# A change to a kernel

A Trainium2 kernel in raw Bass. Each change is traced through the code before it is run; then its result is given, and at the end why.

## The inputs

From the reference program:

~~~python
kernel_name = 'mk_recurrent_d4_jaxref_r8_28fdd6'
~~~

The reference program's inputs, by name, type and shape:

~~~text
L0_attn_x: float32 [4, 512, 128]
L0_attn_W_in: float32 [384, 128]
L0_attn_conv_w: float32 [192, 4]
L0_attn_conv_b: float32 [192]
L0_attn_W_gates: float32 [384, 192]
L0_attn_b_gates: float32 [384]
L0_attn_forget_base: float32 [192]
L0_attn_W_out: float32 [128, 192]
L0_ffn_weight: float32 [128, 128]
L0_ffn_disha: float32 [64, 128]
L1_attn_ln1_w: float32 [2, 128]
L1_attn_ln2_w: float32 [2, 128]
L1_attn_x_maa: float32 [2, 128]
L1_attn_w_maa: float32 [2, 128]
L1_attn_k_maa: float32 [2, 128]
L1_attn_v_maa: float32 [2, 128]
L1_attn_r_maa: float32 [2, 128]
L1_attn_g_maa: float32 [2, 128]
L1_attn_tm_w1: float32 [2, 128, 160]
L1_attn_tm_w2: float32 [2, 5, 32, 128]
L1_attn_td_w1: float32 [2, 128, 64]
L1_attn_td_w2: float32 [2, 64, 128]
L1_attn_time_decay: float32 [2, 2, 64]
L1_attn_time_first: float32 [2, 2, 64]
L1_attn_Wr: float32 [2, 128, 128]
L1_attn_Wk: float32 [2, 128, 128]
L1_attn_Wv: float32 [2, 128, 128]
L1_attn_Wo: float32 [2, 128, 128]
L1_attn_Wg: float32 [2, 128, 128]
L1_attn_gn_w: float32 [2, 128]
L1_attn_gn_b: float32 [2, 128]
L1_attn_ck_maa: float32 [2, 128]
L1_attn_cr_maa: float32 [2, 128]
L1_attn_cWk: float32 [2, 128, 384]
L1_attn_cWv: float32 [2, 384, 128]
L1_attn_cWr: float32 [2, 128, 128]
L1_attn_ln_out_w: float32 [128]
L1_ffn_Wqkv: float32 [6, 128, 3072]
L1_ffn_q_scale: float32 [6, 64]
L1_ffn_k_scale: float32 [6, 64]
L1_ffn_Wo: float32 [6, 1024, 128]
L1_ffn_ln_g: float32 [6, 128]
L1_ffn_ln_b: float32 [6, 128]
L1_ffn_W1: float32 [6, 128, 682]
L1_ffn_b1: float32 [6, 682]
L1_ffn_W2: float32 [6, 341, 128]
L1_ffn_b2: float32 [6, 128]
L2_attn_Wq: float32 [128, 128]
L2_attn_bq: float32 [128]
L2_attn_Wk: float32 [128, 128]
L2_attn_bk: float32 [128]
L2_attn_Wv: float32 [128, 128]
L2_attn_bv: float32 [128]
L2_attn_Wo: float32 [128, 128]
L2_attn_bo: float32 [128]
L2_ffn_gate_weight: float32 [16, 128]
L2_ffn_e_bias: float32 [16]
L2_ffn_gate_proj: float32 [16, 64, 128]
L2_ffn_up_proj: float32 [16, 64, 128]
L2_ffn_down_proj: float32 [16, 128, 64]
L3_attn_Wkqv: float32 [4, 128, 384]
L3_attn_Wm1: float32 [4, 128, 256]
L3_attn_bm1: float32 [4, 256]
L3_attn_Wm2: float32 [4, 128, 128]
L3_attn_bm2: float32 [4, 128]
L3_attn_gn_g: float32 [4, 128]
L3_attn_gn_b: float32 [4, 128]
L3_attn_Wf1: float32 [4, 128, 256]
L3_attn_bf1: float32 [4, 256]
L3_attn_Wf2: float32 [4, 256, 128]
L3_attn_bf2: float32 [4, 128]
L3_attn_ln_g: float32 [4, 128]
L3_attn_ln_b: float32 [4, 128]
L3_ffn_router_prob: float32 [4, 256, 4]
L3_ffn_norm_w: float32 [128]
L3_ffn_norm_b: float32 [128]
L3_ffn_q_w: float32 [128, 128]
L3_ffn_q_b: float32 [128]
L3_ffn_k_w: float32 [128, 128]
L3_ffn_k_b: float32 [128]
L3_ffn_v_w: float32 [128, 128]
L3_ffn_v_b: float32 [128]
L3_ffn_o_w: float32 [128, 128]
L3_ffn_o_b: float32 [128]
~~~

## The kernel

This version passes the check below. Parts that the changes do not touch are left out, as marked.

~~~python
from contextlib import ExitStack, contextmanager
import numpy as np
import concourse.bass as bass
from concourse import mybir
F32 = mybir.dt.float32
ALU = mybir.AluOpType
ACT = mybir.ActivationFunctionType
AX = mybir.AxisListType
P = 128
BATCH = 4
SEQ = 512
TOK = BATCH * SEQ
# ... lines 13 to 22 left out
HC = 96
# ... lines 24 to 26 left out
RAISED = 1
# ... lines 28 to 53 left out
def layer_norm(nc, m, src, dst, gamma=None, beta=None, tag="ln", mean=None, refine=True):
    ps, cen, sq, step = m.psum, m.slab(NSLAB - 1), m.slab(NSLAB - 2), m.slab(NSLAB - 3)
    mean = m.mean if mean is None else mean
    with phase(nc, f"{tag}_mean {tag}_centred {tag}_squared {tag}_var {tag}_std {tag}_own {tag}_normed") as (
# ... lines 58 to 66 left out
        def _(act):
# ... lines 68 to 70 left out
            for b in range(BATCH):
                act.wait_ge(var_ready, b + 1)
                nc.scalar.activation(sq[:, cols(b)], ps[:, 4 + b, :], ACT.Sqrt, bias=m.tiny[:, 0:1]).then_inc(std_ready, 1)
            if beta is not None:
                for b in range(BATCH):
                    act.wait_ge(normed, b + 1)
                    nc.scalar.activation(dst[:, cols(b)], cen[:, cols(b)], ACT.Identity, bias=beta)
# ... lines 78 to 114 left out
        self.slabs = ctx.enter_context(nc.sbuf_tensor("slabs", [P, NSLAB * TOK], F32))
# ... lines 116 to 126 left out
    def slab(self, i, n=1):
        return self.slabs[:, i * TOK:(i + n) * TOK]
# ... lines 129 to 135 left out
def block0(nc, m, ins, x):
# ... lines 137 to 144 left out
    ps = m.psum
# ... lines 146 to 202 left out
    with phase(nc, "gates_product gates_done rate_exp rate_ready rate_step alpha_ready alpha_sq beta_ready state_step") as (
# ... lines 204 to 215 left out
        def _(act):
# ... lines 217 to 219 left out
            for k in range(2):
                dst, bias = (forget, "b_forget") if k == 0 else (inp, "b_inp")
                for n, (c, b) in enumerate(units):
# ... lines 223 to 225 left out
                    nc.scalar.activation(dst[0:HC, c, cols(b)], ps[0:HC, n, :], ACT.Tanh, scale=0.5,
                                         bias=halved[0:HC, 2 * k + c:2 * k + c + 1]).then_inc(gates_done, 1)
            for n, (c, b) in enumerate(units):
                act.wait_ge(gates_done, n + 1)
                nc.scalar.activation(forget[0:HC, c, cols(b)], forget[0:HC, c, cols(b)], ACT.Tanh,
                                     scale=rate[0:HC, c:c + 1], bias=rate[0:HC, c:c + 1]).then_inc(alpha_ready, 1)
            for n, (c, b) in enumerate(units):
                act.wait_ge(alpha_sq, n + 1)
                nc.scalar.activation(beta[0:HC, c, cols(b)], beta[0:HC, c, cols(b)], ACT.Sqrt,
                                     bias=m.tiny[0:HC, 1:2]).then_inc(beta_ready, 1)
# ... lines 236 to 299 left out
def local_transformer(nc, m, ins, xn, g_out):
# ... lines 301 to 323 left out
    with nc.Fori(0, 6) as layer:
        with phase(nc, "layer_loaded tables_scaled") as (block, layer_loaded, tables_scaled):
# ... lines 326 to 329 left out
            def _(act):
                act.wait_ge(layer_loaded, 16)
                for k in range(4):
                    nc.scalar.activation(scaled[:, k, :], tables[:, k, :], ACT.Copy, scale=w("scales", k, 1))
# ... lines 334 to 341 left out
def local_attention(nc, m, w, tables, hA, hB):
    ps = m.psum
# ... lines 344 to 347 left out
    probs = [m.slab(16)[:, 512 * n:512 * n + 512].rearrange("p (h k) -> p h k", h=2) for n in range(2)]
# ... lines 349 to 354 left out
    scores = [m.slab(19)[:, 1024 + 320 * n:1344 + 320 * n].rearrange("p (h k) -> p h k", h=2) for n in range(2)]
# ... lines 356 to 373 left out
    with phase(nc, "ones_ready xs_ready mask_ready qk_product squared norm2_product norm_ready inv_ready rope_product "
                   "qk_ready v_product v_copied score_product masked negmax_ready exp_done "
# ... lines 376 to 378 left out
            qk_ready, v_product, v_copied, score_product, masked, negmax_ready, exp_done,
            pT_ready, pT_copied, pv_done, ctx_copied, ctxT_ready, ctxT_copied, out_product, resid_done, step, recip_step, dve_passed):
        @block.gpsimd
        def _(pool):
            def tile(b, t2, parity, g):
# ... lines 384 to 386 left out
                for side, (half, start) in enumerate(((slice(0, 64), 1), (slice(64, P), 0))):
                    nc.gpsimd.tensor_copy(xs[parity][half, :], hA[half, bass.ds(b, 1), bass.ds(t0 + start, P)]
                                          .rearrange("p o t -> p (o t)")).then_inc(xs_ready, 1)
                    pool.wait_ge(xs_ready, 2 * g + side + 1 + RAISED)
# ... lines 391 to 410 left out
        def _(pe):
            def tile(b, t2, parity, g):
# ... lines 413 to 439 left out
                def score(n):
                    pe.wait_ge(qk_ready, PAIRS * g + n + 1 + RAISED)
                    if n == 0:
                        pe.wait_ge(rope_product, 4 * g + 4 + RAISED)
                    if n == 1:
                        pe.wait_ge(norm_ready, 2 * g + 2 + RAISED)
                    if n >= 2:
                        pe.wait_ge(masked, PAIRS * g + n - 1 + RAISED)
                    for h in range(2):
                        r = slice(64 * h, 64 * h + 64)
                        q = qk[parity][r, n, 0, :]
                        nc.tensor.matmul(S(n, h)[:, 0:REACH], q, qk[1 - parity][r, n, 1, P - REACH:P], start=True, stop=True)
                        last = nc.tensor.matmul(S(n, h)[:, REACH:160], q, qk[parity][r, n, 1, :], start=True, stop=True)
                    last.then_inc(score_product, 1)
                def turn(n):
                    pe.wait_ge(exp_done, PAIRS * g + n + 1 + RAISED)
                    if n == 0:
                        pe.wait_ge(v_copied, g + 1 + RAISED)
                    if n >= 2:
                        pe.wait_ge(pT_copied, PAIRS * g + n - 1 + RAISED)
                    for h in range(2):
                        for k in range(2):
                            last = nc.tensor.transpose(PT(n)[:, h, k, :], probs[n % 2][:, h, k * P:k * P + P], m.ident)
                    last.then_inc(pT_ready, 1)
# ... lines 464 to 478 left out
                for n in range(PAIRS + 2):
                    if n < PAIRS:
                        score(n)
                    if 1 <= n <= PAIRS:
                        turn(n - 1)
# ... lines 484 to 496 left out
        def _(act):
            def tile(b, t2, parity, g):
# ... lines 499 to 506 left out
                def copy_turned(n):
                    act.wait_ge(pT_ready, PAIRS * g + n + 1 + RAISED)
                    if n >= 2:
                        act.wait_ge(pv_done, PAIRS * g + n - 1 + RAISED)
                    nc.scalar.activation(probsT[n % 2], PT(n), ACT.Copy).then_inc(pT_copied, 1)
                square(0)
                act.wait_ge(v_product, g + 1 + RAISED)
                nc.scalar.activation(v[parity][:, :, 0:64], V, ACT.Copy).then_inc(v_copied, 1)
# ... lines 515 to 517 left out
                for n in range(PAIRS + 1):
                    if n < PAIRS:
# ... lines 520 to 522 left out
                        for h in range(2):
                            last = nc.scalar.activation(probs[n % 2][:, h, 96:256], scores[n % 2][:, h, :], ACT.Exp,
                                                        scale=8.0, bias=small[n % 2][:, 2 + h:3 + h])
                        last.then_inc(exp_done, 1)
                    if n >= 1:
                        copy_turned(n - 1)
                act.wait_ge(ctxT_ready, g + 1 + RAISED)
                nc.scalar.activation(contextT, CT, ACT.Copy).then_inc(ctxT_copied, 1)
            tiles(act, tile)
        @block.vector
        def _(dve):
            def tile(b, t2, parity, g):
                t0 = t2 * 256 + parity * P
                dve.wait_ge(pv_done, PAIRS * g + RAISED)
                def rope(j):
                    dve.wait_ge(squared, 2 * g + j + 1 + RAISED)
                    dve.wait_ge(qk_ready, PAIRS * g + RAISED)
                    for k, out in ((0, qk[parity][:, 4 * j:4 * j + 4, :, :]), (1, rotated[j])):
                        for side in range(2):
                            table = tables[:, 2 * side + k:2 * side + k + 1, bass.ds(t0, P)].broadcast_to([P, 4, P])
                            last = nc.vector.tensor_tensor(out[:, :, side, :], QK[:, :, 2 * side + k, :], table, ALU.mult)
# ... lines 544 to 551 left out
                def mask(n):
                    dve.wait_ge(score_product, PAIRS * g + n + 1 + RAISED)
                    if n >= 2:
                        dve.wait_ge(exp_done, PAIRS * g + n - 1 + RAISED)
# ... lines 556 to 558 left out
                    for h in range(2):
                        last = nc.vector.tensor_tensor_reduce(scores[n % 2][:, h, :], S(n, h),
# ... lines 561 to 604 left out
def gated_feed_forward(nc, m, w, x, resid, out):
    ps = m.psum
# ... lines 607 to 609 left out
    with phase(nc, "up_product gelu_done hidden_ready down_product down_added") as (
# ... lines 611 to 633 left out
        def _(act):
            for n, (b, c) in enumerate(units):
# ... lines 636 to 639 left out
                nc.scalar.activation(gates[0:rows, n % 4, :], ps[0:rows, 2 * (n % 3) + 1, :], ACT.Gelu,
                                     bias=w("b_up", 3 + c, 1, rows)).then_inc(gelu_done, 1)
# ... lines 642 to 698 left out
def token_mix(nc, m, w, y, sx, mixes, mix_last, outs):
    ps = m.psum
# ... lines 701 to 725 left out
    with phase(nc, "shift_product scaled mixed_ready projected done low_product low_done decay_product decay_exp decay_tanh decay_step") as (
# ... lines 727 to 788 left out
        def _(act):
            for n, (f, b) in enumerate(units):
                act.wait_ge(projected, n + 1)
                func = [ACT.Tanh, ACT.Copy, ACT.Copy, ACT.Tanh, ACT.Tanh][f]
# ... lines 793 to 796 left out
            for b in range(BATCH):
                act.wait_ge(decay_product, b + 1)
                nc.scalar.activation(decay[:, cols(b)], ps[:, b, :], ACT.Exp, bias=w("time_decay")).then_inc(decay_exp, 1)
# ... lines 800 to 802 left out
def state_scan(nc, m, w, ins, decay, k, v, r, out):
    ps = m.psum
# ... lines 805 to 815 left out
    with phase(nc, "zeroed selected spread_product fed_ready state_ready read_ready gathered "
# ... lines 817 to 820 left out
        def _(act):
            with act.Fori(0, JOBS // 2) as jj:
                for p in range(2):
# ... lines 824 to 826 left out
                    nc.scalar.activation(pick[p].rearrange("p (h j) -> p h j", h=2), src, ACT.Copy).then_inc(selected, 1)
                    nc.scalar.activation(gather[p], spread[:, bass.ds(63 - j, P)], ACT.Copy).then_inc(selected, 1)
# ... lines 829 to 896 left out
    ps = m.psum
    with phase(nc, "gated wo_product") as (block, gated, wo_product):
        @block.gpsimd
        def _(pool):
            for b in range(BATCH):
                nc.gpsimd.tensor_tensor(out[:, cols(b)], out[:, cols(b)], gate[:, cols(b)], ALU.mult).then_inc(gated, 1)
        @block.tensor
        def _(pe):
            for b in range(BATCH):
                pe.wait_ge(gated, b + 1)
                nc.tensor.matmul(ps[:, b, :], w("Wo"), out[:, cols(b)], start=True, stop=True).then_inc(wo_product, 1)
        @block.vector
        def _(dve):
            for b in range(BATCH):
                dve.wait_ge(wo_product, b + 1)
                nc.vector.scalar_tensor_tensor(out=h[:, cols(b)], in0=ps[:, b, :], scalar=0.5, in1=h[:, cols(b)],
                                               op0=ALU.mult, op1=ALU.add)
def channel_mix(nc, m, w, y, sx, h):
    ps = m.psum
    kx, rx, sig = m.slab(6), m.slab(7), m.slab(8)
    hidden = [m.slab(9 + c) for c in range(3)]
    with phase(nc, "kx_ready rx_ready key_product relu_done hidden_ready receptance_product sig_ready value_product own") as (
            block, kx_ready, rx_ready, key_product, relu_done, hidden_ready, receptance_product, sig_ready, value_product, own):
        @block.vector
        def _(dve):
            for x, maa, ready in ((kx, "ck_maa", kx_ready), (rx, "cr_maa", rx_ready)):
                for b in range(BATCH):
                    nc.vector.scalar_tensor_tensor(out=x[:, cols(b)], in0=sx[:, cols(b)], scalar=w(maa),
                                                   in1=y[:, cols(b)], op0=ALU.mult, op1=ALU.add).then_inc(ready, 1)
            link = Chain(dve, own)
            for b in range(BATCH):
                dve.wait_ge(value_product, b + 1)
                dve.wait_ge(sig_ready, b + 1)
                link(nc.vector.scalar_tensor_tensor(out=sig[:, cols(b)], in0=sig[:, cols(b)], scalar=1.0, in1=ps[:, 6 + b % 2, :],
                                                    op0=ALU.add, op1=ALU.mult))
                link(nc.vector.scalar_tensor_tensor(out=h[:, cols(b)], in0=sig[:, cols(b)], scalar=0.5, in1=h[:, cols(b)],
                                                    op0=ALU.mult, op1=ALU.add))
        @block.tensor
        def _(pe):
            def value(b):
                pe.wait_ge(hidden_ready, 3 * b + 3)
                if b >= 2:
                    pe.wait_ge(own, 2 * (b - 1))
                for c in range(3):
                    last = nc.tensor.matmul(ps[:, 6 + b % 2, :], w("cWv", c * P, P), hidden[c][:, cols(b)],
                                            start=(c == 0), stop=(c == 2))
                last.then_inc(value_product, 1)
            for b in range(BATCH):
                pe.wait_ge(kx_ready, b + 1)
                for c in range(3):
                    n = 3 * b + c
                    if n >= 4:
                        pe.wait_ge(relu_done, n - 3)
                    nc.tensor.matmul(ps[:, n % 4, :], w("cWk", c * P, P), kx[:, cols(b)], start=True, stop=True).then_inc(key_product, 1)
            for b in range(BATCH):
                pe.wait_ge(rx_ready, b + 1)
                if b >= 2:
                    pe.wait_ge(sig_ready, b - 1)
                nc.tensor.matmul(ps[:, 4 + b % 2, :], w("cWr"), rx[:, cols(b)], start=True, stop=True).then_inc(receptance_product, 1)
            for b in range(BATCH):
                value(b)
        @block.scalar
        def _(act):
            for n in range(12):
                b, c = n // 3, n % 3
                act.wait_ge(key_product, n + 1)
                nc.scalar.activation(hidden[c][:, cols(b)], ps[:, n % 4, :], ACT.Relu).then_inc(relu_done, 1)
                act.wait_ge(relu_done, n + 1)
                nc.scalar.activation(hidden[c][:, cols(b)], hidden[c][:, cols(b)], ACT.Square).then_inc(hidden_ready, 1)
            for b in range(BATCH):
                act.wait_ge(receptance_product, b + 1)
                nc.scalar.activation(sig[:, cols(b)], ps[:, 4 + b % 2, :], ACT.Tanh, scale=0.5).then_inc(sig_ready, 1)
TOPK = 31
A_PARTS = [("q2", 4 * P), ("k2", 4 * P), ("v2", P), ("o2", P), ("v_row2", P), ("bq2", 4), ("bk2", 4), ("bo2", 1)]
def full_attention(nc, m, xn, out, weights, heads, scale, top, mask=None):
    ps = m.psum
    w = weights
    dh, groups = P // heads, heads // 4
    keys = m.slab(6)[:, 0:groups * SEQ].rearrange("p (g t) -> p g t", g=groups)
    v = m.slab(7)[:, 0:4 * heads * (dh + 1)].rearrange("p (t h d) -> p t h d", t=4, h=heads)
    xb = m.slab(8)[:, 0:SEQ]
    q = m.slab(8)[:, SEQ:SEQ + groups * P].rearrange("p (g t) -> p g t", g=groups)
    ctx = m.slab(8)[:, 1024:1024 + P]
# ... lines 980 to 986 stand in the diff
    kept = [m.slab(12)[:, 512 * n:512 * n + 512] for n in range(2)]
    probsT = [m.slab(13)[:, 512 * n:512 * n + 512].rearrange("p (k q) -> p k q", k=4) for n in range(2)]
    CTX = ps[:, 6, 0:heads * (dh + 1)].rearrange("p (h d) -> p h d", h=heads)
    with nc.Fori(0, BATCH) as batch:
        with phase(nc, "x_staged key_product keys_done value_product ones_set") as (
                block, x_staged, key_product, keys_done, value_product, ones_set):
            @block.vector
            def _(dve):
                nc.vector.tensor_copy(xb, xn[:, bass.ds(batch * SEQ, SEQ)]).then_inc(x_staged, 1)
                nc.vector.memset(v[:, :, :, dh:dh + 1], 1.0)
                for t in range(4):
                    dve.wait_ge(value_product, t + 1)
                    nc.vector.tensor_copy(v[:, t, :, 0:dh], ps[:, 4 + t, 0:P].rearrange("p (h d) -> p h d", h=heads))
            @block.tensor
            def _(pe):
                pe.wait_ge(x_staged, 1)
                for c in range(groups):
                    nc.tensor.matmul(ps[:, c, :], w["k"](c), xb, start=True, stop=True).then_inc(key_product, 1)
                for t in range(4):
                    nc.tensor.matmul(ps[:, 4 + t, 0:P], xb[:, t * P:t * P + P], w["v"], start=True, stop=False)
                    nc.tensor.matmul(ps[:, 4 + t, 0:P], m.ones_row, w["v_row"],
                                     start=False, stop=True).then_inc(value_product, 1)
            @block.scalar
            def _(act):
                for c in range(groups):
                    act.wait_ge(key_product, c + 1)
                    nc.scalar.activation(keys[:, c, :], ps[:, c, :], ACT.Identity, bias=w["bk"](c))
        with phase(nc, "q_product q_ready score_product scores_copied picked negmax_ready exp_done kept_ready probs_ready "
                       "pT_ready pT_copied pv_done ctx_ready ctxT_product ctxT_copied out_product out_done top_step norm_step "
                       "dve_passed pool_passed", raised=True) as (
                block, q_product, q_ready, score_product, scores_copied, picked, negmax_ready, exp_done, kept_ready, probs_ready,
                pT_ready, pT_copied, pv_done, ctx_ready, ctxT_product, ctxT_copied, out_product, out_done, top_step, norm_step,
                dve_passed, pool_passed):
            @block.tensor
            def _(pe):
                with pe.Fori(0, 4) as t:
                    u0 = t * heads
                    pe.wait_ge(out_done, t + RAISED)
                    for c in range(groups):
                        last = nc.tensor.matmul(ps[:, 7, c * P:c * P + P], w["q"](c), xn[:, bass.ds(batch * SEQ + t * P, P)],
                                                start=True, stop=True)
                    last.then_inc(q_product, 1)
                    pe.wait_ge(q_ready, groups * (t + 1) + RAISED)
                    def score(n):
                        if n < 4:
                            pe.wait_ge(scores_copied, u0 + RAISED)
                        else:
                            pe.wait_ge(scores_copied, u0 + n - 3 + RAISED)
                        rows = slice(32 * (n % 4), 32 * (n % 4) + dh)
                        nc.tensor.matmul(ps[:, n % 4, :], q[rows, n // 4, :], keys[rows, n // 4, :],
                                         start=True, stop=True).then_inc(score_product, 1)
                    def turn(n):
                        pe.wait_ge(probs_ready, u0 + n + 1 + RAISED)
                        if n >= 2:
                            pe.wait_ge(pT_copied, u0 + n - 1 + RAISED)
                        for k in range(4):
                            last = nc.tensor.transpose(ps[:, 4 + n % 2, k * P:k * P + P], probs[n % 4][:, k * P:k * P + P], m.ident)
                        last.then_inc(pT_ready, 1)
                    def weigh(n):
                        pe.wait_ge(pT_copied, u0 + n + 1 + RAISED)
                        for k in range(4):
                            last = nc.tensor.matmul(CTX[:, n, :], probsT[n % 2][:, k, :], v[:, k, n, :], start=(k == 0), stop=(k == 3))
                        last.then_inc(pv_done, 1)
# ... lines 1050 to 1059 stand in the diff
                    nc.tensor.transpose(ps[:, 7, 0:P], ctx, m.ident).then_inc(ctxT_product, 1)
                    pe.wait_ge(ctxT_copied, t + 1 + RAISED)
                    nc.tensor.matmul(ps[:, 7, 0:P], w["o"], ctxT, start=True, stop=True).then_inc(out_product, 1)
            @block.scalar
            def _(act):
                with act.Fori(0, 4) as t:
                    u0 = t * heads
                    def copy_turned(n):
                        act.wait_ge(pT_ready, u0 + n + 1 + RAISED)
                        if n >= 2:
                            act.wait_ge(pv_done, u0 + n - 1 + RAISED)
                        nc.scalar.activation(probsT[n % 2], ps[:, 4 + n % 2, :].rearrange("p (k q) -> p k q", k=4),
# ... lines 1072 to 1101 stand in the diff
            @block.vector
            def _(dve):
                with dve.Fori(0, 4) as t:
                    u0 = t * heads
                    dve.wait_ge(q_product, t + 1 + RAISED)
                    for c in range(groups):
                        nc.vector.tensor_scalar(q[:, c, :], ps[:, 7, c * P:c * P + P], w["bq"](c), None, ALU.add).then_inc(q_ready, 1)
                    steps = 7 if top else 1
                    for n in range(0, heads, 2):
                        dve.wait_ge(scores_copied, u0 + n + 2 + RAISED)
                        if n >= 4:
                            dve.wait_ge(exp_done if top else probs_ready, u0 + n - 2 + RAISED)
# ... lines 1114 to 1120 stand in the diff
                                    hold(dve, dve_passed)
                                if k % 2 == 0:
                                    nc.vector.max(eight, wk if k else s).then_inc(top_step, 1)
                                else:
                                    nc.vector.match_replace(out=wk, in_to_replace=eight, in_values=s if k == 1 else wk,
                                                            imm_value=MASKED).then_inc(top_step, 1)
                        for side in range(2):
                            mx = tops[(n + side) % 4]
                            dve.wait_ge(top_step, (u0 + n) * steps + 2 * steps - 1 + side + RAISED)
                            nc.vector.tensor_scalar(mx[:, 32:33], mx[:, 0:1], -scale, None, ALU.mult).then_inc(negmax_ready, 1)
                    dve.wait_ge(pv_done, u0 + heads + RAISED)
                    dve.wait_ge(ctxT_product, t + RAISED)
                    link = Chain(dve, norm_step, t + RAISED)
                    link(nc.vector.reciprocal(inv, CTX[:, :, dh]))
                    nc.vector.tensor_tensor(ctx.rearrange("p (h d) -> p h d", h=heads), CTX[:, :, 0:dh],
                                            inv.rearrange("p (h o) -> p h o", o=1).broadcast_to([P, heads, dh]),
                                            ALU.mult).then_inc(ctx_ready, 1)
                    if mask is not None:
                        dve.wait_ge(ctxT_product, t + 1 + RAISED)
                        nc.vector.tensor_tensor(ctxT, ps[:, 7, 0:P], mask[:, bass.ds(t * P, P)], ALU.mult).then_inc(ctxT_copied, 1)
                    dve.wait_ge(out_product, t + 1 + RAISED)
                    o = out[:, bass.ds(batch * SEQ + t * P, P)]
                    if mask is None:
                        nc.vector.tensor_scalar(o, ps[:, 7, 0:P], w["bo"], None, ALU.add).then_inc(out_done, 1)
                    else:
                        nc.vector.scalar_tensor_tensor(out=o, in0=ps[:, 7, 0:P], scalar=w["bo"], in1=mask[:, bass.ds(t * P, P)],
                                                       op0=ALU.add, op1=ALU.mult).then_inc(out_done, 1)
            if top:
                @block.gpsimd
                def _(pool):
                    with pool.Fori(0, 4) as t:
                        u0 = t * heads
# ... lines 1153 to 1159 stand in the diff
                            nc.gpsimd.tensor_tensor(probs[n % 4], probs[n % 4], kept[n % 2], ALU.mult).then_inc(probs_ready, 1)
EXPERTS, GROUPS, PICKED_GROUPS, PICKED = 16, 4, 2, 4
M_PARTS = [("router", EXPERTS), ("gate", 8 * P), ("up", 8 * P), ("down", 8 * P), ("rows", 8 * P), ("e_bias", TOK // P * EXPERTS)]
def experts(nc, m, w, xn, g_out):
    ps = m.psum
    tiles, n = TOK // P, TOK // P * EXPERTS
    area = m.slab(6)
    sc, choice, cmp, rank, other = (area[:, 256 * i:256 * i + 256].rearrange("p (t e) -> p t e", e=EXPERTS) for i in range(5))
    pair, gsum, grank, gcmp = (area[:, 1280 + 64 * i:1344 + 64 * i].rearrange("p (t g) -> p t g", g=GROUPS) for i in range(4))
    denom = area[:, 1600:1616]
    combineT = m.slab(7)
    with phase(nc, "logits_ready sig_ready route_step turned combineT_done") as (
            block, logits_ready, sig_ready, route_step, turned, combineT_done):
        @block.tensor
        def _(pe):
            for t in range(tiles):
                last = nc.tensor.matmul(ps[:, 0, t * EXPERTS:t * EXPERTS + EXPERTS], xn[:, t * P:t * P + P], w("router"),
                                        start=True, stop=True)
            last.then_inc(logits_ready, 1)
            pe.wait_ge(turned, 1)
            for t in range(tiles):
                last = nc.tensor.transpose(ps[0:EXPERTS, 4 + t // 4, (t % 4) * P:(t % 4) * P + P], choice[:, t, :], m.ident)
            last.then_inc(turned, 1)
        @block.scalar
        def _(act):
            act.wait_ge(logits_ready, 1)
            nc.scalar.activation(sc, ps[:, 0, 0:n].rearrange("p (t e) -> p t e", e=EXPERTS), ACT.Sigmoid).then_inc(sig_ready, 1)
            act.wait_ge(turned, 2)
            for b in range(BATCH):
                nc.scalar.activation(combineT[0:EXPERTS, cols(b)], ps[0:EXPERTS, 4 + b, :], ACT.Copy)
        @block.vector
        def _(dve):
            link = Chain(dve, route_step)
            v = nc.vector
            dve.wait_ge(sig_ready, 1)
            link(v.tensor_tensor(choice, sc, w("e_bias").rearrange("p (t e) -> p t e", e=EXPERTS), ALU.add))
            c4 = choice.rearrange("p t (g k) -> p t g k", k=4)
            pairs = [(i, j) for i in range(4) for j in range(i + 1, 4)]
            for q, (i, j) in enumerate(pairs):
                dst = gsum if q == 0 else pair
                link(v.tensor_tensor(dst, c4[:, :, :, i], c4[:, :, :, j], ALU.add))
                if q:
                    link(v.tensor_tensor(gsum, gsum, pair, ALU.max))
            link(v.memset(grank, 0.0))
            rank_before(link, v, grank, gsum, gcmp, GROUPS)
            link(v.tensor_scalar(gcmp, grank, PICKED_GROUPS - 0.5, None, ALU.is_lt))
            mask = gcmp.rearrange("p t (g o) -> p t g o", o=1).broadcast_to([P, tiles, GROUPS, 4])
            link(v.tensor_tensor(other.rearrange("p t (g k) -> p t g k", k=4), c4, mask, ALU.mult))
            link(v.memset(rank, 0.0))
            rank_before(link, v, rank, other, cmp, EXPERTS)
            link(v.tensor_scalar(cmp, rank, PICKED - 0.5, None, ALU.is_lt))
            link(v.tensor_tensor(sc, sc, cmp, ALU.mult))
            link(v.reduce_sum(denom, sc, axis=AX.X))
            link(v.tensor_scalar(denom, denom, 1e-20, None, ALU.add))
            link(v.reciprocal(denom, denom))
            link(v.tensor_tensor(choice, sc, denom.rearrange("p (t o) -> p t o", o=1).broadcast_to([P, tiles, EXPERTS]), ALU.mult))
            v.memset(area[:, 1700:1701], 0.0).then_inc(turned, 1)
    acts = [m.slab(8)[:, 512 * i:512 * i + 512] for i in range(4)]
    units = [(b, c) for b in range(BATCH) for c in range(8)]
    with phase(nc, "expert_product silu_done act_step act_ready down_product down_copied") as (
            block, expert_product, silu_done, act_step, act_ready, down_product, down_copied):
        @block.tensor
        def _(pe):
            def down(n):
                b, c = units[n]
                pe.wait_ge(act_ready, n + 1)
                if b >= 2 and c == 0:
                    pe.wait_ge(down_copied, b - 1)
                last = nc.tensor.matmul(ps[:, 6 + b % 2, :], w("down", c * P, P), acts[n % 4], start=(c == 0), stop=(c == 7))
                last.then_inc(down_product, 1)
            for n, (b, c) in enumerate(units):
                if n >= 2:
                    pe.wait_ge(act_ready, n - 1)
                bank = 3 * (n % 2)
                nc.tensor.matmul(ps[:, bank, :], w("gate", c * P, P), xn[:, cols(b)], start=True, stop=True)
                nc.tensor.matmul(ps[:, bank + 1, :], w("up", c * P, P), xn[:, cols(b)], start=True, stop=True)
                nc.tensor.matmul(ps[:, bank + 2, :], w("rows", c * P, P)[0:EXPERTS, :], combineT[0:EXPERTS, cols(b)],
                                 start=True, stop=True).then_inc(expert_product, 1)
                if n >= 1:
                    down(n - 1)
# ... lines 1240 to 1315 left out
def retention(nc, m, w, falloff, h, r, batch):
    ps = m.psum
    hb, k, q = (m.slab(6)[:, 512 * i:512 * i + 512] for i in range(3))
    v = m.slab(7)[:, 0:512].rearrange("p (t d) -> p t d", t=4)
    kept = [m.slab(8)[:, 512 * n:512 * n + 512] for n in range(4)]
    keptT = [m.slab(9)[:, 512 * n:512 * n + 512].rearrange("p (k q) -> p k q", k=4) for n in range(4)]
    sums = m.slab(7)[:, 512:544]
    with phase(nc, "h_staged qk_product qk_done v_product v_done score_product decayed denom_ready divided "
# ... lines 1324 to 1327 left out
        def _(pe):
# ... lines 1329 to 1339 left out
            for t in range(4):
                pe.wait_ge(divided, t + 1)
                for c in range(t + 1):
                    last = nc.tensor.transpose(ps[:, t, c * P:c * P + P], kept[t][:, c * P:c * P + P], m.ident)
# ... lines 1344 to 1349 left out
        def copy_turned(act, t):
            act.wait_ge(turned, t + 1)
            nc.scalar.activation(keptT[t][:, 0:t + 1, :], ps[:, t, 0:(t + 1) * P].rearrange("p (k q) -> p k q", q=P),
                                 ACT.Copy).then_inc(turned_copied, 1)
        @block.scalar
        def _(act):
            nc.scalar.activation(hb, h[:, bass.ds(batch * SEQ, SEQ)], ACT.Copy).then_inc(h_staged, 1)
            for i, dst in enumerate((k, q)):
                act.wait_ge(qk_product, i + 1)
                nc.scalar.activation(dst, ps[:, i, :], ACT.Copy).then_inc(qk_done, 1)
            act.wait_ge(v_product, 1)
            nc.scalar.activation(v, ps[:, 2, :].rearrange("p (t d) -> p t d", t=4), ACT.Copy).then_inc(v_done, 1)
            for t in range(4):
                n = (t + 1) * P
                act.wait_ge(denom_ready, t + 1)
                nc.scalar.activation(kept[t][:, 0:n], kept[t][:, 0:n], ACT.Copy, scale=sums[:, 8 * t + 2:8 * t + 3]).then_inc(divided, 1)
                if t >= 1:
                    copy_turned(act, t - 1)
            copy_turned(act, 3)
        @block.vector
        def _(dve):
            link = Chain(dve, denom_step)
            for t in range(4):
# ... lines 1373 to 1375 left out
                link(nc.vector.tensor_tensor_reduce(kept[t][:, 0:n], ps[:, 4 + t, 0:n], falloff[:, t, 0:n], 1.0, 0.0,
# ... lines 1377 to 1384 left out
def retention_feed_forward(nc, m, w, r, h):
    ps = m.psum
# ... lines 1387 to 1389 left out
    with phase(nc, "m1_product silu_done a_ready m2_product m2_done sum_product centred squared square_product std_ready "
# ... lines 1391 to 1406 left out
        def _(act):
            for b in range(BATCH):
                act.wait_ge(m1_product, b + 1)
                nc.scalar.activation(a[:, cols(b)], ps[:, 2 * b + 1, :], ACT.Silu, bias=w("bm1", 1, 1)).then_inc(silu_done, 1)
            for b in range(BATCH):
                act.wait_ge(m2_product, b + 1)
                nc.scalar.activation(y[:, cols(b)], ps[:, 2 * b, :], ACT.Identity, bias=w("bm2"),
# ... lines 1414 to 1419 left out
            nc.scalar.activation(stats[:, 16:16 + BATCH], ps[:, 3, 0:BATCH], ACT.Sqrt, scale=1.0 / SEQ,
                                 bias=m.tiny[:, 0:1]).then_inc(std_ready, 1)
            for b in range(BATCH):
                act.wait_ge(scale_ready, 1)
                nc.scalar.activation(y[:, cols(b)], y[:, cols(b)], ACT.Identity, bias=w("gn_b"),
# ... lines 1425 to 1444 left out
    with phase(nc, "f1_product gelu_done f2_product") as (block, f1_product, gelu_done, f2_product):
# ... lines 1446 to 1456 left out
        def _(act):
            for n, (b, c) in enumerate(units):
                act.wait_ge(f1_product, n + 1)
                nc.scalar.activation(hidden[c][:, cols(b)], ps[:, n % 4, :], ACT.Gelu, bias=w("bf1", c, 1)).then_inc(gelu_done, 1)
# ... lines 1461 to 1553 left out
def local_layer(i, n):
    inner = HEADS1 * HD1
    turn = (np.arange(inner).reshape(HEADS1, 2, HD1 // 2)[:, ::-1]).reshape(-1)
    wq, wk, wv = (i["L1_ffn_Wqkv"][n][:, c * inner:(c + 1) * inner] for c in range(3))
    qk = np.stack([a.reshape(P, 8, P) for a in (wq, wq[:, turn], wk, wk[:, turn])], 2).reshape(P, -1)
    qs, ks, half = i["L1_ffn_q_scale"][n], i["L1_ffn_k_scale"][n], turn[:HD1]
# ... lines 1560 to 1587 left out
def spread_heads(a, heads):
    out = np.zeros((a.shape[0], heads, 32), a.dtype)
    out[:, :, :P // heads] = a.reshape(-1, heads, P // heads)
# ... lines 1591 to 1655 left out
~~~

## The check

Each version is built for the chip and then run in the instruction-level simulator with its race detector on. The run must end, and the outputs must be finite and agree with the reference within bounds. A version can fail by a data race, a semaphore race, a deadlock, NaN or inf, wrong values, a read of memory that it has not written, or a refusal by the build. The simulator fills memory that was never written with NaN and refuses most reads of bytes that still belong to an earlier tile. The race detector takes semaphore waits and drains, with what follows from them, as order. Queue order serves between TensorE's matmuls and transposes, except in the row-tile case below; on another engine it does not order a compute instruction's write after an earlier compute instruction's read, whatever the distance. It also counts as data races, when nothing orders them, two engines on one PSUM bank and 32-partition quadrant, reads included; two matmuls from different row tiles of one tiling mode into one bank and quadrant; and two Pool instructions in which different Q7 cores both read or both write the same 16 partitions, the cores being counted from each operand's start partition. A wait on an engine's compute instruction covers its earlier compute instructions. Most reads of SBUF or PSUM bytes last written under another tensor's name are refused, padding included.

## Change 1, to the kernel above

~~~diff
--- before.py
+++ after.py
@@ -980,7 +980,7 @@
     ctxT = m.slab(8)[:, 1152:1280]
     inv = m.slab(8)[:, 1280:1280 + heads]
     final = m.slab(8)[:, 1408:1408 + P]
-    scores = [m.slab(9)[:, 512 * n:512 * n + 512] for n in range(4)]
+    scores = [m.slab(9 + 5 * (n // 4))[:, 512 * (n % 4):512 * (n % 4) + 512] for n in range(8)]
     work = [m.slab(10)[:, 512 * n:512 * n + 512] for n in range(2)]
     tops = [m.slab(8)[:, 1536 + 40 * n:1576 + 40 * n] for n in range(4)]
     probs = [m.slab(11)[:, 512 * n:512 * n + 512] for n in range(4)]
@@ -1050,10 +1050,11 @@
                     for n in range(4):
                         score(n)
                     for n in range(0, heads, 2):
-                        for side in range(2):
-                            if n + 4 < heads:
-                                score(n + 4 + side)
-                            turn(n + side)
+                        turn(n)
+                        turn(n + 1)
+                        if n % 4 == 0 and n + 4 < heads:
+                            for ahead in range(4):
+                                score(n + 4 + ahead)
                         weigh(n)
                         weigh(n + 1)
                     pe.wait_ge(ctx_ready, t + 1 + RAISED)
@@ -1072,30 +1073,31 @@
                                              ACT.Copy).then_inc(pT_copied, 1)
                     def copy_scores(n):
                         act.wait_ge(score_product, u0 + n + 1 + RAISED)
-                        if n >= 4:
-                            act.wait_ge(kept_ready if top else probs_ready, u0 + n - 3 + RAISED)
+                        if n >= 8:
+                            act.wait_ge(kept_ready if top else probs_ready, u0 + n - 7 + RAISED)
                             if top:
-                                act.wait_ge(exp_done, u0 + n - 3 + RAISED)
-                        nc.scalar.activation(scores[n % 4], ps[:, n % 4, :], ACT.Copy).then_inc(scores_copied, 1)
+                                act.wait_ge(exp_done, u0 + n - 7 + RAISED)
+                        nc.scalar.activation(scores[n % 8], ps[:, n % 4, :], ACT.Copy).then_inc(scores_copied, 1)
                     def exponential(n):
                         act.wait_ge(negmax_ready, u0 + n + 1 + RAISED)
                         if n >= 4:
                             act.wait_ge(pT_ready, u0 + n - 3 + RAISED)
                         if top:
-                            nc.scalar.activation(probs[n % 4], scores[n % 4], ACT.Exp, bias=tops[n % 4][:, 32:33],
+                            nc.scalar.activation(probs[n % 4], scores[n % 8], ACT.Exp, bias=tops[n % 4][:, 32:33],
                                                  scale=scale).then_inc(exp_done, 1)
                         else:
-                            nc.scalar.activation(probs[n % 4], scores[n % 4], ACT.Exp, bias=tops[n % 4][:, 32:33],
+                            nc.scalar.activation(probs[n % 4], scores[n % 8], ACT.Exp, bias=tops[n % 4][:, 32:33],
                                                  scale=scale).then_inc(probs_ready, 1)
                     for n in range(4):
                         copy_scores(n)
                     for n in range(0, heads, 2):
                         exponential(n)
                         exponential(n + 1)
-                        for side in range(2):
-                            if n + 4 < heads:
-                                copy_scores(n + 4 + side)
-                            copy_turned(n + side)
+                        copy_turned(n)
+                        copy_turned(n + 1)
+                        if n % 4 == 0 and n + 4 < heads:
+                            for ahead in range(4):
+                                copy_scores(n + 4 + ahead)
                     act.wait_ge(ctxT_product, t + 1 + RAISED)
                     if mask is None:
                         nc.scalar.activation(ctxT, ps[:, 7, 0:P], ACT.Copy).then_inc(ctxT_copied, 1)
@@ -1114,7 +1116,7 @@
                         hold(dve, dve_passed)
                         for k in range(steps):
                             for side in range(2):
-                                mx, s, wk = tops[(n + side) % 4], scores[(n + side) % 4], work[side]
+                                mx, s, wk = tops[(n + side) % 4], scores[(n + side) % 8], work[side]
                                 eight = mx[:, 8 * (k // 2):8 * (k // 2) + 8]
                                 if k:
                                     dve.wait_ge(top_step, (u0 + n) * steps + 2 * k - 1 + side + RAISED)
@@ -1153,7 +1155,7 @@
                         for n in range(heads):
                             pool.wait_ge(negmax_ready, u0 + n + 1 + RAISED)
                             hold(pool, pool_passed)
-                            nc.gpsimd.tensor_scalar(kept[n % 2], scores[n % 4], tops[n % 4][:, TOPK - 1:TOPK], None,
+                            nc.gpsimd.tensor_scalar(kept[n % 2], scores[n % 8], tops[n % 4][:, TOPK - 1:TOPK], None,
                                                     ALU.is_ge).then_inc(kept_ready, 1)
                             pool.wait_ge(kept_ready, u0 + n + 1 + RAISED)
                             pool.wait_ge(exp_done, u0 + n + 1 + RAISED)
~~~

### Trace

1. The hunks in order.
- Hunk 1: `scores` goes from 4 views in slab 9 to 8, with n = 0..3 in slab 9 and n = 4..7 in slab 14.
- Hunk 2 (PE): `score` for heads n+4..n+7 is issued in one batch after `turn(n)`, `turn(n + 1)` when n % 4 == 0. PSUM banks stay n % 4.
- Hunk 3 (ACT): `copy_scores` waits on `kept_ready`/`exp_done` only from n >= 8, with threshold n - 7. The destination is `scores[n % 8]`. Copies of four heads come after `copy_turned(n)`, `copy_turned(n + 1)`.
- Hunk 4 (DVE): `s` becomes `scores[(n + side) % 8]`; `tops` stays % 4.
- Hunk 5 (Pool): reads `scores[n % 8]`; `tops[n % 4]` and `kept[n % 2]` are unchanged.

2. How many heads? `("q2", 4 * P)` is 512 columns, `spread_heads` gives each head 32 columns, and `("bq2", 4)` gives four groups, so that part set has 16 heads. The line that calls `full_attention` with `top` set is left out. `TOPK = 31` stands directly above `A_PARTS`, and `scores % 8` has a purpose only with more than four heads. The traces below use heads = 16.

3. Is the new space free? Slab 14 lies inside the slabs, since `m.slab(19)` is used elsewhere. Within this function the printed views use slabs 6 to 13. Whether `xn`, `out` or `mask` lives in slab 14 is decided by lines left out. Each view 4..7 takes 512 columns at 512 * (n % 4), which ends at 2048 = TOK. The first reader of `scores[4]` is DVE at n = 4, behind `scores_copied` >= u0 + 6 (plus RAISED), so ACT has written it.

4. Could the batches deadlock? PE runs score 0..3, turn 0, 1, score 4..7, weigh 0, 1, turn 2, 3, weigh 2, 3, turn 4, 5, score 8..11. ACT runs copies 0..3, exp 0, 1, turned 0, 1, copies 4..7, exp 2, 3, turned 2, 3, exp 4, 5, turned 4, 5, copies 8..11.
- `score(4)` needs `scores_copied` 1, long reached. `score(8)` needs 5, given in ACT's first trip.
- `copy_turned(2)` needs `pv_done` 1, which PE's `weigh(0)` issues before `turn(2)`.
- DVE at n = 4 needs `scores_copied` 6, and at n = 8 needs 10; copies 8..11 are made in ACT's trip n = 4, before exp 6.
- In the last batch (n = 8) heads 12..15 are copied, and at n = 12 the test `n + 4 < heads` is 16 < 16, so nothing is issued.
Every wait points to an earlier item, so no cycle appears.

5. Are the score buffers reused safely? `copy_scores(8)` overwrites `scores[0]` after `kept_ready` 1 and `exp_done` 1. DVE's reads of head 0 precede `negmax_ready` 1, which both exp 0 and Pool's compare wait for. Copy 11 needs 4 of each. The slot distance 8 matches n - 7. Bank reuse is also ordered, since `score(n)` waits for `scores_copied` n - 3.

6. The removed wait had another effect. For heads 4..7, `copy_scores(n)` used to wait for `kept_ready` u0 + n - 3. DVE waits on `scores_copied` before it rewrites `tops[(n + side) % 4]`, and Pool reads the same memory: `nc.gpsimd.tensor_scalar(kept[n % 2], scores[n % 8], tops[n % 4][:, TOPK - 1:TOPK]`. That is column 30. `tops` still has four slots, so who now orders Pool's read before DVE's write?

7. DVE trip n = 4 rewrites `tops[0]` and `tops[1]`. It waits for `scores_copied` 6 and `exp_done` 2. Copies 4 and 5 follow `copy_turned(1)` on ACT, which waited for `pT_ready` 2. PE's `turn(1)` waited for `probs_ready` 2, which Pool increments after waiting for `kept_ready` 2. Pool's compares 0 and 1 are therefore ordered before this write, through the moved copies.

8. DVE trip n = 6 rewrites `tops[2]` and `tops[3]`. Its waits are `dve.wait_ge(scores_copied, u0 + n + 2 + RAISED)`, that is 8, and `dve.wait_ge(exp_done if top else probs_ready, u0 + n - 2 + RAISED)`, that is 4.
- `scores_copied` 8 comes from copy 7, in ACT's first batch. Before it ACT had waited for `pT_ready` 2 and `score_product` 8. PE's `score(7)` comes after only `turn(0)` and `turn(1)`. Both paths reach Pool's `probs_ready` 2 and no further.
- `exp_done` 4 comes from exp 3. For n = 2 and 3 the `pT_ready` wait is skipped (`if n >= 4`), and the other wait is `negmax_ready` 4, from DVE itself.
Neither path covers Pool's compare 2 or 3.

9. Could another line close it? `top_step` and `negmax_ready` are DVE's own. `hold(dve, dve_passed)` takes DVE's own semaphore, and Pool's `hold` takes `pool_passed`, a different one; no printed line makes DVE wait for Pool here. Pool's compare 2 waits for `negmax_ready` 3, which only bounds it from below. A slow Pool may still be on head 2 when DVE's `nc.vector.max(eight, ...)` writes `tops[2]`; with k = 6 that covers columns 24:32, including column 30. Before the change, copy 6 waited for `kept_ready` 3 and copy 7 for `kept_ready` 4, and this supplied the order.

10. The same gap returns at n = 10. `scores_copied` 12 reaches only `pT_ready` 6, hence compares 0..5, and `exp_done` 8 says nothing about compares 6 and 7, which read `tops[2]` and `tops[3]`. The Trainium skill's architecture page says engines run in parallel and synchronise only through semaphores, so nothing else orders DVE after Pool.

11. Remaining places. `probs[n % 4]` is guarded by `pT_ready` n - 3. `kept` and its product are both on Pool. Across t, DVE waits for `pv_done` of all heads, so the next trip's writes to `tops` come after Pool's last product. With `top` false only exp reads `tops`, and DVE's wait on `probs_ready` covers it.

12. Weighing: buffers, banks and progress hold up. The write after read on `tops[2]` and `tops[3]` between Pool and DVE has lost its semaphore path when `top` is set and heads >= 8. A detector that takes waits as order meets it in the first t trip, at n = 6. The forecast is a data race; the remaining doubt is the unprinted head count of the `top` call.

Verdict before the run: it fails with a data race (chance of passing: 6 in 100).

### Result

The version failed with a data race.

~~~text
RaceCondition: Single-core race (core 0)
WRITE(slabs) without proper synchronization with prior op READ(slabs) which is Pool instruction #1823, but this WRITE is only synchronized with Pool instructions through #1822.
Prior Instruction I-6845 :  PL TensorScalarPtr out=[dt.float32@slabs_set+24576:[[40960, 128], [1, 512]]] in=[dt.float32@slabs_set+19456:[[40960, 128], [1, 512]], dt.float32@slabs_set+18030:[[40960, 128], [1, 1]]] op0=AluOpType.is_ge reverse0=False op1=AluOpType.bypass reverse1=False apply_transpose=False is_tensor_scalar_addr=False is_scalar_tensor_tensor=False is_tensor_tensor_scan=False negate_second_output=False  update:S[kept_ready]++1
Current Instruction I-6463 : DVE Max out=[dt.float32@slabs_set+18024:[[40960, 128], [1, 8]]] in=[dt.float32@slabs_set+20480:[[40960, 128], [1, 512]]]  update:S[top_step]++1
~~~

## Trying a fix

Steps 8 and 9 found this. 18030 is `tops[2]` column 30, read with `scores[2]` (19456) by Pool's compare 2; DVE's write at 18024 is its columns 24:32 in trip n = 6. DVE itself must wait for compares up to n - 3; restored ACT waits would undo the early copies.

~~~diff
--- before.py
+++ after.py
@@ -1114,4 +1114,6 @@
                         if n >= 4:
                             dve.wait_ge(exp_done if top else probs_ready, u0 + n - 2 + RAISED)
+                            if top:
+                                dve.wait_ge(kept_ready, u0 + n - 2 + RAISED)
                         hold(dve, dve_passed)
                         for k in range(steps):
~~~

At n = 6 DVE now waits for `kept_ready` 4, at n = 10 for 8, so both compares on the reused slots come first. No cycle appears: compare 3 needs `negmax_ready` 4 and product 2, which needs `exp_done` 3, all from before trip 6. Pool waits on each `kept_ready` increment itself, so later ones stay ordered. The remaining risk is slab 14, whose other users may stand in left-out lines. Chance of passing: 90 in 100.

The patched version passed the check.

The run confirms the wait in the simulator, not on a chip. It cures the fault and keeps the batches, giving up DVE's freedom to pass Pool's compares; at n = 4, 8 and 12 that order already existed. The "must" in "DVE itself must wait" is too strong: eight `tops` slots would also serve. "restored ACT waits would undo the early copies" is false: with the batches kept they would deadlock. With both old waits, copy 6 would wait for `exp_done` 3; with the `kept_ready` wait alone, copy 7 would wait for `kept_ready` 4. Each needs exp 2, which ACT issues after copy 7.

## Why change 1 failed

The deciding rule comes from the check: only semaphore waits and drains, with what follows from them, order one engine's write after another's read. Before the change ACT's `kept_ready` waits protected `tops` as well as `scores`, because DVE waited for the copies behind them. The Trainium skill's architecture page calls unsynced concurrent access a real hazard, so a late Pool on a chip could threshold head 2 with another head's value.

The trace in hindsight. Step 8 decided it, and step 9 named the column and the k = 6 write. Step 11 is false in "With `top` false only exp reads `tops`": DVE also reads it, in `mx[:, 0:1]`. That read increments `negmax_ready`, which exp waits for, so the conclusion stands. Its "`kept` and its product are both on Pool" is not enough either, since by the check Pool's queue does not order a write after an earlier read; the unchanged `pool.wait_ge(kept_ready, u0 + n + 1 + RAISED)` supplies that order: passed after compare n - 1, it covers product n - 2. Step 2's 16 heads rested on a left-out call; the Pool compare in the message settles that `top` was set, but the number 16 is not shown. Step 3's doubt about slab 14 is settled for the simulator only, by the patched version's pass. Step 10's gap at n = 10 follows from the code, and with 16 heads it returns at n = 14, which the trace does not list: `scores_copied` 16 reaches only `pT_ready` 10, and compares 10 and 11 stay uncovered. The patched version's wait, for 8 and then 12, closes both.

To carry over. When one buffer is deepened and its reuse wait is relaxed, list every other buffer still at the old depth that relied on that wait through another engine, and find a wait that still covers its last reader.
